# A change to a kernel

A Trainium2 kernel in raw Bass. Each change is traced through the code before it is run; then its result is given, and at the end why.

## The inputs

The reference program's inputs, by name, type and shape:

~~~text
x: float32 [128, 32, 128]
ctx_2048: float32 [128, 257, 256]
mask_BxS2_if0: int32 [128, 257]
L0_xattn_Wq: float32 [128, 1024]
L0_xattn_Wkv: float32 [256, 2048]
L0_xattn_null_kv: float32 [2, 64]
L0_xattn_Wout: float32 [1024, 128]
L0_xattn_ln_scale: float32 [128]
L0_xattn_ln_bias: float32 [128]
L0_attn_Wq: float32 [128, 128]
L0_attn_bq: float32 [128]
L0_attn_Wk: float32 [128, 128]
L0_attn_bk: float32 [128]
L0_attn_Wv: float32 [128, 128]
L0_attn_bv: float32 [128]
L0_attn_Wo: float32 [128, 128]
L0_attn_bo: float32 [128]
L0_attn_temperature: float32 []
L0_attn_landmark_idx: int32 [64]
L0_ffn_w_router: float32 [8, 128]
L0_ffn_w_up: float32 [8, 512, 128]
L0_ffn_b_up: float32 [8, 512]
L0_ffn_w_down: float32 [8, 128, 512]
L0_ffn_b_down: float32 [8, 128]
L1_xattn_W_in: float32 [128, 128]
L1_xattn_b_in: float32 [128]
L1_xattn_g_res: float32 [128]
L1_xattn_g_init: float32 [256]
L1_attn_in_proj_w: float32 [512, 128]
L1_attn_conv_weight: float32 [256, 4]
L1_attn_conv_bias: float32 [256]
L1_attn_A_log: float32 [16]
L1_attn_D: float32 [256]
L1_attn_delta_w: float32 [16, 256]
L1_attn_delta_b: float32 [16]
L1_attn_B_w: float32 [16, 256]
L1_attn_C_w: float32 [16, 256]
L1_attn_out_proj_w: float32 [128, 256]
L1_ffn_scale: float32 [128]
L1_ffn_gate_w: float32 [16, 128]
L1_ffn_gate_b: float32 [16]
L1_ffn_mlp1_w: float32 [16, 256, 128]
L1_ffn_mlp1_b: float32 [16, 256]
L1_ffn_mlp2_w: float32 [16, 128, 128]
L1_ffn_mlp2_b: float32 [16, 128]
L2_xattn_w_qkv: float32 [384, 128]
L2_xattn_w_proj: float32 [128, 128]
L2_xattn_b_proj: float32 [128]
L2_attn_ln1_w: float32 [128]
L2_attn_ln1_b: float32 [128]
L2_attn_ln2_w: float32 [128]
L2_attn_ln2_b: float32 [128]
L2_attn_Wr: float32 [128, 128]
L2_attn_Wk: float32 [128, 128]
L2_attn_Wv: float32 [128, 128]
L2_attn_Wo: float32 [128, 128]
L2_attn_decay: float32 [128]
L2_attn_u: float32 [128]
L2_attn_Wfk: float32 [512, 128]
L2_attn_Wfv: float32 [128, 512]
L2_attn_Wfr: float32 [128, 128]
L2_ffn_in_proj_w: float32 [384, 128]
L2_ffn_in_proj_b: float32 [384]
L2_ffn_out_w: float32 [128, 128]
L2_ffn_out_b: float32 [128]
L2_ffn_ln1_g: float32 [128]
L2_ffn_ln1_b: float32 [128]
L2_ffn_router_w: float32 [8, 128]
L2_ffn_router_b: float32 [8]
L2_ffn_w1: float32 [8, 128, 128]
L2_ffn_b1: float32 [8, 128]
L2_ffn_w2: float32 [8, 128, 128]
L2_ffn_b2: float32 [8, 128]
L2_ffn_ln2_g: float32 [128]
L2_ffn_ln2_b: float32 [128]
L3_xattn_W_in: float32 [128, 128]
L3_xattn_b_in: float32 [128]
L3_xattn_g_res: float32 [128]
L3_xattn_g_init: float32 [256]
L3_attn_W_qkv: float32 [384, 128]
L3_attn_W_out: float32 [128, 128]
L3_attn_b_out: float32 [128]
L3_attn_rel_emb: float32 [257, 16]
L3_ffn_W1: float32 [512, 128]
L3_ffn_b1: float32 [512]
L3_ffn_W2: float32 [128, 512]
L3_ffn_b2: float32 [128]
~~~

## The kernel

This version passes the check below. Parts that the changes do not touch are left out, as marked.

~~~python
from contextlib import ExitStack
import numpy as np
import concourse.bass as bass
from concourse import mybir
ALU = mybir.AluOpType
ACT = mybir.ActivationFunctionType
F32 = mybir.dt.float32
I32 = mybir.dt.int32
AX = mybir.AxisListType.X
ds = bass.ds
B, S, D = 128, 32, 128
TOK = B * S
P = 128
TILES = TOK // P
BT = P // S
CHUNK = 512
TC = CHUNK // P
CHUNKS = TOK // CHUNK
# ... lines 19 to 21 left out
H16 = 16
DH = 8
# ... lines 24 to 29 left out
    def __init__(self, eng, sem, base=0, per=None):
        self.eng, self.sem, self.base, self.per, self.n = eng, sem, base, per, 0
# ... lines 32 to 41 left out
    def sem(self, name):
        self.sems.append(self.nc.alloc_semaphore(name=name))
        return self.sems[-1]
# ... lines 45 to 59 left out
    def sb(name, shape, dt=F32):
        return ctx.enter_context(nc.sbuf_tensor(name, list(shape), dt))
# ... lines 62 to 64 left out
def bcast(ap, axis, n):
    ap = ap.unsqueeze(axis)
    shape = list(ap.shape)
    shape[axis] = n
    return ap.broadcast_to(shape)
def normalise(k, name, src, gain=None, bias=None, twice=False, keep=None,
# ... lines 71 to 73 left out
    PARTS = ((0, 20), (20, TILES))
    BANKS = 4
    with ctx:
        sb, ps = buffers(nc, ctx)
        stats = sb(f"{name}_stats", [P, TILES, 6])
        nmean = sb(f"{name}_nmean", [P, TILES])
        diff = sb(f"{name}_diff", [P, TILES])
        sums = sb(f"{name}_sums", [P, TILES])
        var = sb(f"{name}_var", [P, TILES])
        var2 = sb(f"{name}_var2", [P, 2, TILES])
        rstd = sb(f"{name}_rstd", [P, TILES])
        total = sb(f"{name}_total", [P, TILES])
        more = sb(f"{name}_more", [P, TILES])
        shift = sb(f"{name}_shift", [P, 2, TILES])
        expo = sb(f"{name}_expo", [P, TILES])
# ... lines 89 to 99 left out
        ready = k.sem(f"{name}_ready")
# ... lines 101 to 103 left out
        stored = [k.sem(f"{name}_stored{c}") for c in range(CHUNKS)]
# ... lines 105 to 109 left out
        both = twice and (keep is not None or residual)
# ... lines 111 to 309 left out
def mixture(k, norm, name, E, UT, dest, kind, wr, br, wu, bu, wd, bd):
# ... lines 311 to 313 left out
    N = E * UT
# ... lines 315 to 321 left out
        sb, ps = buffers(nc, ctx)
# ... lines 323 to 529 left out
def depool(k):
    nc = k.nc
    ctx = Stage(k)
    with ctx:
        sb, ps = buffers(nc, ctx)
# ... lines 535 to 548 left out
        patch = sb("dp_patch", [P, TILES, C])
        square = sb("dp_square", [P, 2, C])
        sumsq = sb("dp_sumsq", [P, TILES])
        expo = sb("dp_expo", [P, TILES])
        rms = sb("dp_rms", [P, TILES])
        hp = sb("dp_hp", [P, TILES * D])
# ... lines 555 to 576 left out
        with nc.Block() as block:
# ... lines 578 to 600 left out
            def _(act):
                act.wait_ge(patch_loaded, 16 * BT)
                for t in range(TILES):
# ... lines 604 to 618 left out
            def _(v):
# ... lines 620 to 632 left out
                v.wait_ge(squared, TILES)
# ... lines 634 to 636 left out
                for t in range(TILES):
# ... lines 638 to 642 left out
            def _(pe):
                pe.wait_ge(onehot_ready, 1)
                pe.wait_ge(hp_ready, TILES)
# ... lines 646 to 662 left out
        sb, ps = buffers(nc, ctx)
# ... lines 664 to 735 left out
        sb, ps = buffers(nc, ctx)
# ... lines 737 to 917 left out
def network(k, norm, name, wu, bu, wd, bd=None, wg=None, ternary=False):
    nc = k.nc
    N = 4
    ctx = Stage(k)
    with ctx:
        sb, ps = buffers(nc, ctx)
# ... lines 924 to 928 left out
        low = sb(f"{name}_low", [P, N * D])
# ... lines 930 to 967 left out
        with nc.Block() as block:
# ... lines 969 to 1029 left out
            def _(v):
                ln = Chain(v, link)
                if ternary:
                    v.wait_ge(loaded, LOADS * 16)
                    for j, w in enumerate((w_up, w_down)):
                        flat = w[:].rearrange("p n d -> p (n d)")
                        ln(v.tensor_scalar(low[:], flat, -1.0, None, ALU.mult))
                        ln(v.tensor_tensor(low[:], low[:], flat, ALU.max))
                        v.tensor_reduce(rowsum[:, j:j + 1], low[:], AX, ALU.add).then_inc(sums_ready, 1)
# ... lines 1039 to 1042 left out
                    for j, w in enumerate((w_up, w_down)):
                        flat = w[:].rearrange("p n d -> p (n d)")
                        ln(v.tensor_scalar(flat, flat, unit[:, j:j + 1], None, ALU.mult))
                        ln(v.tensor_scalar(low[:], flat, -0.5, None, ALU.is_lt))
                        ln(v.tensor_scalar(flat, flat, 0.5, None, ALU.is_gt))
                        v.tensor_tensor(flat, flat, low[:], ALU.subtract).then_inc(weights_ready, 1)
# ... lines 1049 to 1073 left out
def layer2_attn(k):
# ... lines 1075 to 1077 left out
    WAY = 2 * BC
    with ctx:
        sb, ps = buffers(nc, ctx)
# ... lines 1081 to 1087 left out
        kk = sb("r_kk", [P, WAY, S])
# ... lines 1089 to 1100 left out
        both = sb("r_both", [P, BC, S])
# ... lines 1102 to 1130 left out
        with nc.Block() as block:
# ... lines 1132 to 1151 left out
            def _(act):
# ... lines 1153 to 1155 left out
                def inputs(j, p):
# ... lines 1157 to 1159 left out
                    for f, to in ((1, kk[:]), (2, vv[:, p])):
# ... lines 1161 to 1164 left out
                    act.activation(uk[:], kk[:], ACT.Identity, bias=bonus[:]).then_inc(inputs_ready, 1)
# ... lines 1166 to 1188 left out
            def _(v):
# ... lines 1190 to 1201 left out
                def step(i, p, after, first=False):
                    ln = Chain(v, link, i * LINKS, LINKS)
                    v.wait_ge(inputs_ready, (i + 1) * 6)
                    ln(v.tensor_tensor_scan(pk[:].rearrange(flat), w_step[:].rearrange(flat), kk[:].rearrange(flat),
                                            -1e38, ALU.add, ALU.max))
                    ln(v.tensor_tensor(qq[:, :, 1:S], pk[:, :, 0:S - 1], uk[:, :, 1:S], ALU.max))
                    v.tensor_tensor(f2[:], kk[:], pk[:], ALU.subtract)
# ... lines 1209 to 1242 left out
def layer3_attn(k):
# ... lines 1244 to 1246 left out
    G = 4
    W = TC * G * S
    with ctx:
        sb, ps = buffers(nc, ctx)
# ... lines 1251 to 1255 left out
        own_head = sb("a_own_head", [P, G])
# ... lines 1257 to 1269 left out
        def fetch(sp):
            for to, name in ((w_qk, "L3_attn_w_qk"), (w_v, "L3_attn_w_v"), (w_out, "L3_attn_w_outT"),
                             (bias, "L3_attn_bias"), (own_head, "own_head"), (own_batch, "own_batch")):
# ... lines 1273 to 1285 left out
        vm_ready = k.sem("a_vm_ready")
        scores_done = k.sem("a_scores_done")
# ... lines 1288 to 1299 left out
        with nc.Block() as block:
            @block.tensor
            def _(pe):
                pe.wait_ge(loaded, 16 * 7)
                def scores(i):
# ... lines 1305 to 1315 left out
                    for r in range(G):
# ... lines 1317 to 1324 left out
                        mm.then_inc(scores_done, 1)
                def contexts(i):
                    pe.wait_ge(turned, i + 1)
                    pe.wait_ge(vm_ready, i + 1)
# ... lines 1329 to 1354 left out
            def _(act):
                def inputs(i):
# ... lines 1357 to 1359 left out
                    act.wait_ge(scores_done, i * G)
                    act.activation(qs[:], psA[:, 0], ACT.Copy, scale=DH ** -0.5).then_inc(q_ready, 1)
                    act.wait_ge(v_in, i + 1)
                    act.wait_ge(vm_ready, i)
# ... lines 1364 to 1385 left out
            def _(g):
                g.wait_ge(loaded, 16 * 7)
                with g.Fori(0, CHUNKS) as i:
# ... lines 1389 to 1395 left out
                    val.then_inc(vm_ready, 1)
            @block.vector
            def _(v):
                v.wait_ge(loaded, 16 * 7)
                def softmax(i):
                    ln = Chain(v, link, i * LINKS, LINKS)
                    v.wait_ge(k_in, i + 1)
                    v.wait_ge(scores_done, i * G)
                    v.tensor_tensor(km[:].rearrange("p t q j -> p q t j"),
                                    bcast(psA[:, 1].rearrange("p (t j) -> p t j", t=TC), 1, G),
                                    bcast(bcast(own_head[:], 2, TC), 3, P), ALU.mult).then_inc(k_ready, 1)
                    for r in range(G):
                        v.wait_ge(scores_done, i * G + r + 1)
# ... lines 1409 to 1439 left out
        sb, ps = buffers(nc, ctx)
# ... lines 1441 to 1489 left out
def batch_attention(k):
    nc = k.nc
    ctx = Stage(k)
    G = 4
    VS = 4
    HALF = H16 // 2
    with ctx:
        sb, ps = buffers(nc, ctx)
# ... lines 1498 to 1501 left out
        own_head = sb("b_own_head", [P, G])
        xs = sb("b_xs", [P, 2, P])
        qs = sb("b_qs", [P, 2, P])
        kk = sb("b_kk", [P, P])
# ... lines 1506 to 1514 left out
        def fetch(sp):
# ... lines 1516 to 1519 left out
            sp.dma_start(own_head[:], k.a["own_head"]).then_inc(loaded, 16)
# ... lines 1521 to 1536 left out
        scores_done = k.sem("b_scores_done")
# ... lines 1538 to 1545 left out
        with nc.Block() as block:
            @block.gpsimd
            def _(g):
                def tokens(s, slot, fresh):
                    if not fresh:
                        g.wait_ge(projected, s - 1)
                        g.nop(nofuse=True)
                    g.tensor_copy(xs[:, slot].unsqueeze(1), XTpos[:, ds(s, 1), :]).then_inc(xs_ready, 1)
                def keys(s, slot):
                    g.wait_ge(k_ready, s + 1)
                    g.nop(nofuse=True)
                    g.tensor_tensor(km[:, slot], bcast(kk[:], 1, G), bcast(own_head[:], 2, P), ALU.mult)\
# ... lines 1558 to 1564 left out
                tokens(0, 0, True)
                tokens(1, 1, True)
# ... lines 1567 to 1573 left out
                with g.Fori(0, S // VS - 1) as i:
                    for b in range(VS):
                        tokens(i * VS + b + 2, b % 2, False)
                        keys(i * VS + b + 2, b % 2)
                        values(i * VS + b + 2, (b + 2) % VS)
                for b in range(2):
                    tokens(S - 2 + b, b, False)
# ... lines 1581 to 1583 left out
            def _(pe):
# ... lines 1585 to 1595 left out
                def scores(s, slot, fresh):
# ... lines 1597 to 1604 left out
                    mm.then_inc(scores_done, 1)
# ... lines 1606 to 1647 left out
            def _(act):
                act.wait_ge(loaded, 80)
                act.wait_ge(consts_set, 2)
                def queries(s, slot, fresh):
# ... lines 1652 to 1657 left out
                    act.activation(kk[:], psA[:, P:2 * P], ACT.Identity, bias=b_k[:]).then_inc(k_ready, 1)
# ... lines 1659 to 1686 left out
            def _(v):
# ... lines 1688 to 1691 left out
                def maxima(s):
                    v.wait_ge(scores_done, s + 1)
# ... lines 1694 to 1724 left out
def layer2_xattn(k):
    nc = k.nc
    ctx = Stage(k)
    G = 4
# ... lines 1729 to 1735 left out
    with ctx:
        sb, ps = buffers(nc, ctx)
# ... lines 1738 to 1741 left out
        own_head = sb("x_own_head", [P, G])
# ... lines 1743 to 1758 left out
        def fetch(sp):
            for to, name in ((w_qk, "L2_xattn_w_qk"), (w_v, "L2_xattn_w_v"), (w_proj, "L2_xattn_w_projT"),
                             (own_head, "own_head")):
# ... lines 1762 to 1782 left out
        scores_done = k.sem("x_scores_done")
# ... lines 1784 to 1795 left out
        with nc.Block() as block:
            @block.sync
            def _(sp):
                sp.wait_ge(cleared, 2)
                def load(m, slot, fresh):
                    if not fresh:
                        sp.wait_ge(scores_done, (m - 1) * G * 2)
# ... lines 1803 to 1859 left out
            def _(pe):
# ... lines 1861 to 1873 left out
                def scores(i, h, b, first):
# ... lines 1875 to 1879 left out
                    for half in range(2):
# ... lines 1881 to 1887 left out
                        mm.then_inc(scores_done, 1)
# ... lines 1889 to 1970 left out
            def _(act):
                act.wait_ge(loaded, LOADS * 16)
                act.wait_ge(cleared, 2)
                def tokens(i, h, first):
                    if not first:
                        act.wait_ge(vself_in, (i - 1) * GROUPS)
                    act.activation(xs[:, h], k.XT[:, ds(i * CHUNK, CHUNK)], ACT.Copy).then_inc(xs_ready, 1)
# ... lines 1978 to 2007 left out
                def chunk(i, h, first, last):
                    for b in range(BC):
# ... lines 2010 to 2016 left out
                        if b == Q_AT - 4 and not last:
                            tokens(i + 1, 1 - h, first)
# ... lines 2019 to 2022 left out
                tokens(0, 0, True)
# ... lines 2024 to 2034 left out
            def _(v):
                v.wait_ge(loaded, LOADS * 16)
                v.wait_ge(cleared, 2)
                def queries(i, h, j, first):
                    v.wait_ge(q_ready, i + 1)
                    if not first:
                        v.wait_ge(scores_done, (i - 1) * BC * 2)
                    part = slice(j * G, (j + 1) * G)
                    v.tensor_tensor(qm[:, h, part].rearrange("p b q i -> p q b i"),
                                    bcast(qs[:].rearrange("p (b i) -> p b i", b=BC)[:, part], 1, G),
                                    bcast(bcast(own_head[:], 2, G), 3, S), ALU.mult).then_inc(qm_ready, 1)
                def maxima(n, b):
                    for half in range(2):
                        v.wait_ge(scores_done, n * 2 + half + 1)
# ... lines 2049 to 2056 left out
                def pick(n, c, first):
# ... lines 2058 to 2062 left out
                    v.tensor_tensor(om[:], psO[:].rearrange("p (q i) -> p q i", q=G),
                                    bcast(own_head[:], 2, S), ALU.mult).then_inc(masked, 1)
# ... lines 2065 to 2076 left out
                    for b in range(BC):
                        n = i * BC + b
                        q = b // G
                        maxima(n, b)
                        if not (first and b < 2):
                            copy(n - 2, (b - 2) % BC, first)
                        if b % G == OUT_AT and not (first and q == 0):
                            add(i + (1 if q else 0), i * GROUPS + q - 1)
                        if not (first and b < 3):
                            if (b - 3) % G == 0 and not (first and b < 2 * G + 3):
                                v.wait_ge(out_done, i * GROUPS + (b - 3) // G - 1)
                            pick(n - 3, (b - 3) % BC, first)
                        if Q_AT < b <= Q_AT + GROUPS and not last:
                            queries(i + 1, 1 - h, b - Q_AT - 1, first)
                        invert(n, b % SC)
                for j in range(GROUPS):
                    queries(0, 0, j, True)
                chunk(0, 0, True, False)
                with v.Fori(0, CHUNKS // 2 - 1) as i:
                    chunk(i * 2 + 1, 1, False, False)
                    chunk(i * 2 + 2, 0, False, False)
                chunk(CHUNKS - 1, 1, False, True)
                copy(B - 2, BC - 2, False)
                pick(B - 3, BC - 3, False)
                copy(B - 1, BC - 1, False)
                pick(B - 2, BC - 2, False)
                pick(B - 1, BC - 1, False)
                add(CHUNKS, NG - 1)
def layer0_attn(k):
    nc = k.nc
    G = 4
    V = DH + 1
    REG = 1e-6
    NL = 64
    k_dram = nc.dram_tensor("l_k_dram", (TILES, P, G, G * S), F32).ap()
    r_dram = nc.dram_tensor("l_r_dram", (B, S, H16 * V), F32).ap()
    y_dram = nc.dram_tensor("l_y_dram", (B, S, H16 * V), F32).ap()
    q_dram = nc.dram_tensor("l_q_dram", (CHUNKS, P, G * CHUNK), F32).ap()
    ctx = Stage(k)
    with ctx:
        sb, _ = buffers(nc, ctx)
        A = sb("l_A", [P, S, H16, S])
        kernel_matrices(k, q_dram, k_dram, A, r_dram)
        read = {"w_out": sb("y_w_out", [P, D]),
                "own_batch": sb("y_own_batch", [P, G]),
                "b_row": sb("y_b_row", [P, D]),
                "pt": sb("y_pt", [P, 2, G, TC, G, S])}
        loaded = k.sem("y_loaded")
        pt_loaded = [k.sem(f"y_pt{n}_loaded") for n in range(2)]
        def fetch(sp):
            sp.dma_start(read["w_out"][:], k.a["L0_attn_WoT"]).then_inc(loaded, 16)
            sp.dma_start(read["own_batch"][:], k.a["own_batch"]).then_inc(loaded, 16)
            sp.dma_start(read["b_row"][:], k.a["L0_attn_bo"].partition_broadcast(P)).then_inc(loaded, 16)
            for n in range(2):
                sp.dma_start(read["pt"][:, n].rearrange("p r t q i -> p (r t q i)"), q_dram[n])\
                    .then_inc(pt_loaded[n], 16)
        landmark_solve(k, A, r_dram, y_dram, REG, NL, fetch)
        landmark_read(k, q_dram, y_dram, read, loaded, pt_loaded)
def kernel_matrices(k, q_dram, k_dram, A, r_dram):
    nc = k.nc
    G = 4
    V = DH + 1
    ctx = Stage(k)
    with ctx:
        sb, ps = buffers(nc, ctx)
        w_kq = sb("l_w_kq", [P, 4, P])
        b_kq = sb("l_b_kq", [P, 4])
        b_kq2 = sb("l_b_kq2", [P, 4])
        w_tok = sb("l_w_tok", [P, 3 * D])
        b_tok = sb("l_b_tok", [P, 3 * D])
        own_head = sb("l_own_head", [P, G])
        own_batch = sb("l_own_batch", [P, G])
        temp = sb("l_temp", [P, 1])
        ninv = sb("l_ninv", [P, 1])
        kk = sb("l_kk", [P, 2, CHUNK])
        lk = sb("l_lk", [P, 4, CHUNK])
        rk = sb("l_rk", [P, 2, G, CHUNK])
        tok = sb("l_tok", [P, TC, 3 * D])
        sq = sb("l_sq", [P, TC, 2 * D])
        norm = sb("l_norm", [P, TC, 2, H16])
# ... lines 2157 to 2163 stand in the diff
                             (own_head, "own_head"), (own_batch, "own_batch")):
                sp.dma_start(to[:], k.a[name]).then_inc(loaded, 16)
            sp.dma_start(b_tok[:], k.a["L0_attn_b_tok"].partition_broadcast(P)).then_inc(loaded, 16)
            sp.dma_start(temp[:], k.a["L0_attn_temperature"].partition_broadcast(P)).then_inc(loaded, 16)
        normalise(k, "n0a", k.X, fetch=fetch)
        psA = ps("l_psA", [P, 2, CHUNK])
        psS = ps("l_psS", [P, G, CHUNK])
        psR = ps("l_psR", [P, 2, CHUNK])
        consts_set = k.sem("l_consts_set")
        in_done = k.sem("l_in_done")
        in_read = k.sem("l_in_read")
        kk_ready = k.sem("l_kk_ready")
        kk_squared = k.sem("l_kk_squared")
        tok_in = k.sem("l_tok_in")
# ... lines 2178 to 2184 stand in the diff
        dist_ready = k.sem("l_dist_ready")
        exp_k_done = k.sem("l_exp_k_done")
        exp_q_done = k.sem("l_exp_q_done")
        turned = k.sem("l_turned")
        temp_ready = k.sem("l_temp_ready")
        right_done = [k.sem(f"l_right{n}_done") for n in range(2)]
# ... lines 2191 to 2197 stand in the diff
        with nc.Block() as block:
            @block.sync
            def _(sp):
                def place(i):
                    sp.wait_ge(k_stored[i % 2], (i // 2 + 1) * TC * 16)
                    sp.dma_start(A[i * BC:(i + 1) * BC].rearrange("b i h j -> b (i h j)"),
                                 k_dram[i * TC:(i + 1) * TC].rearrange("t (b i) r c -> (t b) (i r c)", b=BT))\
                        .then_inc(k_placed, 16)
                for i in range(CHUNKS):
                    if i == CHUNKS - 1:
                        place(i - 1)
                    sp.wait_ge(exp_k_done, i + 1)
                    for t in range(TC):
# ... lines 2211 to 2231 stand in the diff
                    if f < 2 and i:
                        pe.wait_ge(tok_read, i * TC - 1 + f)
                    elif f >= 2:
                        pe.wait_ge(in_read, i * 4 + f - 1)
                    pe.matmul(psA[:, f % 2], w_kq[:, f], k.XT[:, i * CHUNK:(i + 1) * CHUNK],
                              start=True, stop=True).then_inc(in_done, 1)
                def project_tokens(i):
                    for t in range(TC):
                        at = i * CHUNK + t * P
                        if t < 2:
                            pe.wait_ge(in_read, i * 4 + t + 3)
                        else:
                            pe.wait_ge(tok_read, i * TC + t - 1)
                        pe.matmul(psA[:, t % 2, 0:3 * D], k.XT[:, at:at + P], w_tok[:],
                                  start=True, stop=True).then_inc(tok_in, 1)
                def distances(i, m):
                    pe.wait_ge(in_read, i * 4 + m * 2 + 2)
# ... lines 2249 to 2255 stand in the diff
                            for b in range(BT):
                                at = t * P + b * S
                                mm = pe.matmul(psS[b * S:(b + 1) * S, r, t * P:(t + 1) * P],
                                               lk[low:low + 64, m * 2 + r // 2, at:at + S],
                                               rk[low:low + 64, r // 2, :, at:at + S], start=True, stop=True)
                        mm.then_inc(scores_done, 1)
                def right_sides(i):
                    pe.wait_ge(exp_k_done, i + 1)
                    pe.wait_ge(vm_ready, i + 1)
                    for t in range(TC):
                        for half in range(2):
                            if i or t:
                                pe.wait_ge(right_read[half], i * TC + t)
                            for h in range(half * 8, half * 8 + 8):
                                mm = pe.matmul(psR[0:S, half, h % 8 * G * V:(h % 8 + 1) * G * V],
                                               dist[:, i % 2, h // G, t * G + h % G, :],
                                               vm[:, t, h].rearrange("p b d -> p (b d)"), start=True, stop=True)
                            mm.then_inc(right_done[half], 1)
                pe.wait_ge(loaded, 112)
                for f in range(4):
                    project(0, f)
                project_tokens(0)
                for f in range(2):
                    project(1, f)
                pe.wait_ge(consts_set, 4)
                for i in range(CHUNKS):
                    distances(i, 0)
                    distances(i, 1)
# ... lines 2284 to 2291 stand in the diff
            @block.scalar
            def _(act):
                def keys(i):
# ... lines 2295 to 2301 stand in the diff
                        act.wait_ge(scores_done, (i - 1) * 2 * G + (m + 1) * G)
                    for f in range(m * 2, m * 2 + 2):
                        act.wait_ge(in_done, i * 4 + f + 1)
                        for low in (0, 2 * S):
                            x = act.activation(lk[low:low + S, f], psA[low:low + S, f % 2], ACT.Identity,
                                               scale=-2.0, bias=b_kq2[low:low + S, f:f + 1])
                        x.then_inc(in_read, 1)
                def squares(i):
                    act.wait_ge(tok_read, (i + 1) * TC)
                    if i:
                        act.wait_ge(norm_ready, i)
                    act.activation(sq[:], tok[:, :, 0:2 * D], ACT.Square).then_inc(squared, 1)
                def exponentials(i, m):
                    act.wait_ge(dist_ready, i * 2 + m + 1)
                    act.activation(dist[:, slot(i, m)], dist[:, slot(i, m)], ACT.Exp, scale=ninv[:])\
# ... lines 2317 to 2327 stand in the diff
                act.wait_ge(consts_set, 4)
                keys(0)
                left(0, 0)
                left(0, 1)
                squares(0)
                for i in range(CHUNKS):
                    more = i + 1 < CHUNKS
                    if more:
                        keys(i + 1)
                        left(i + 1, 0)
                    exponentials(i, 0)
# ... lines 2339 to 2355 stand in the diff
                        for half in range(2):
                            g.wait_ge(right_done[half], i * TC)
                    for t in range(TC):
                        val = g.tensor_tensor(vm[:, t, :, :, 0:DH],
                                              bcast(tok[:, t, 2 * D:].rearrange("p (h d) -> p h d", d=DH), 2, G),
                                              bcast(bcast(own_batch[:], 1, H16), 3, DH), ALU.mult)
                    val.then_inc(vm_ready, 1)
# ... lines 2363 to 2369 stand in the diff
                v.wait_ge(loaded, 112)
                v.tensor_scalar(b_kq2[:], b_kq[:], -2.0, None, ALU.mult).then_inc(consts_set, 1)
                v.memset(lk[:], 1.0).then_inc(consts_set, 1)
                v.tensor_copy(vm[:, :, :, :, DH].rearrange("p t h b -> p (t h) b"),
                              bcast(own_batch[:], 1, TC * H16)).then_inc(consts_set, 1)
                v.reciprocal(temp[:], temp[:]).then_inc(temp_ready, 1)
# ... lines 2376 to 2390 stand in the diff
                        v.wait_ge(squared, i)
                    for t in range(TC):
                        v.wait_ge(tok_in, i * TC + t + 1)
                        v.tensor_tensor(tok[:, t], psA[:, t % 2, 0:3 * D], b_tok[:], ALU.add).then_inc(tok_read, 1)
                def norms(i):
                    v.wait_ge(squared, i + 1)
                    v.tensor_reduce(norm[:].rearrange("p t m h -> p t (m h)"),
                                    sq[:].rearrange("p t (h d) -> p t h d", d=DH), AX, ALU.add).then_inc(norm_ready, 1)
                    v.wait_ge(norm_ready, i + 1)
                def complete(i, m):
                    if m == 0 and i >= 2:
                        v.wait_ge(right_done[0], (i - 1) * TC)
                        v.wait_ge(right_done[1], (i - 1) * TC)
                        v.wait_ge(k_stored[i % 2], i // 2 * TC * 16)
                    if m == 1 and i:
                        v.wait_ge(turned, i)
                    for r in range(G):
                        v.wait_ge(scores_done, (i * 2 + m) * G + r + 1)
                        v.tensor_tensor(dist[:, slot(i, m), r].rearrange("p (t q) j -> p t q j", t=TC),
                                        psS[:, r].rearrange("p (t q j) -> p t q j", t=TC, q=G),
                                        bcast(norm[:, :, 1 - m, r * G:(r + 1) * G], 3, S), ALU.add)\
                            .then_inc(scores_read[r], 1)
                    v.wait_ge(scores_read[G - 1], i * 2 + m + 1)
                    v.tensor_scalar(dist[:, slot(i, m)], dist[:, slot(i, m)], 0.0, None, ALU.max)\
                        .then_inc(dist_ready, 1)
                def turn_queries(i):
                    v.wait_ge(exp_q_done, i + 1)
                    if i:
                        v.wait_ge(q_stored, i * 16)
                    v.transpose(turn[:].rearrange("p r w j -> p (r w j)"),
                                dist[:, 2].rearrange("p r w j -> p (r w j)")).then_inc(turned, 1)
                right_operand(0)
                tokens(0)
                norms(0)
                for i in range(CHUNKS):
                    more = i + 1 < CHUNKS
                    complete(i, 0)
# ... lines 2428 to 2436 stand in the diff
    V = DH + 1
    RUN = 4
    PART = 8
    ctx = Stage(k)
    with ctx:
        sb, ps = buffers(nc, ctx)
        rr = sb("s_rr", [P, S, H16, V])
        tmp = sb("s_tmp", [P, PART, H16, S])
        tmp_r = sb("s_tmp_r", [P, PART * 2, H16, V])
        col = sb("s_col", [P, H16, S])
        idx_i = sb("s_idx_i", [P, NL], I32)
        idx = sb("s_idx", [P, NL])
        wrap = sb("s_wrap", [P, NL])
        pos = sb("s_pos", [P, S])
        hit = sb("s_hit", [P, S, NL])
        cnt = sb("s_cnt", [P, S])
        land = sb("s_land", [P, S])
        land_i = sb("s_land_i", [P, S], I32)
        any_f = sb("s_any_f", [P, S // RUN])
        any_i = sb("s_any_i", [P, S // RUN], I32)
        diag = sb("s_diag", [P, S])
        piv = sb("s_piv", [P, H16])
        loaded = k.sem("s_loaded")
        rr_loaded = k.sem("s_rr_loaded")
        link = k.sem("s_link")
        solved = k.sem("s_solved")
        stored = k.sem("s_stored")
        with nc.Block() as block:
            @block.sync
            def _(sp):
                sp.dma_start(idx_i[:], k.a["L0_attn_landmark_idx"].partition_broadcast(P)).then_inc(loaded, 16)
                sp.dma_start(pos[:], k.a["pos"].partition_broadcast(P)).then_inc(loaded, 16)
                sp.dma_start(rr[:].rearrange("p i h d -> p i (h d)"), r_dram).then_inc(rr_loaded, 16)
                fetch(sp)
                sp.wait_ge(solved, 1)
                sp.dma_start(y_dram, rr[:].rearrange("p i h d -> p i (h d)")).then_inc(stored, 16)
                sp.wait_ge(stored, 16)
            @block.vector
            def _(v):
                ln = Chain(v, link)
                v.wait_ge(loaded, 32)
                ln(v.tensor_copy(idx[:], idx_i[:]))
                ln(v.tensor_scalar(wrap[:], idx[:], 0.0, float(S), ALU.is_lt, ALU.mult))
                ln(v.tensor_tensor(idx[:], idx[:], wrap[:], ALU.add))
                ln(v.tensor_scalar(idx[:], idx[:], 0.0, float(S - 1), ALU.max, ALU.min))
                ln(v.tensor_tensor(hit[:], bcast(idx[:], 1, S), bcast(pos[:], 2, NL), ALU.is_equal))
                ln(v.tensor_reduce(cnt[:], hit[:], AX, ALU.add))
                ln(v.tensor_scalar(land[:], cnt[:], 1.0, None, ALU.min))
                ln(v.tensor_scalar(cnt[:], cnt[:], 1.0, None, ALU.max))
                ln(v.reciprocal(diag[:], cnt[:]))
                ln(v.tensor_scalar(diag[:], diag[:], REG, None, ALU.mult))
                ln(v.tensor_copy(land_i[:], land[:]))
                ln(v.tensor_reduce(any_f[:], land[:].rearrange("p (m n) -> p m n", n=RUN), AX, ALU.max))
                ln(v.tensor_copy(any_i[:], any_f[:]))
                v.wait_ge(rr_loaded, 16)
                def eliminate(n):
                    W = S - n - 1
                    ln(v.tensor_scalar(piv[:], A[:, n, :, n], diag[:, n:n + 1], None, ALU.add))
                    ln(v.reciprocal(piv[:], piv[:]))
                    ln(v.tensor_tensor(rr[:, n], rr[:, n], bcast(piv[:], 2, V), ALU.mult))
                    if W == 0:
                        return
                    ln(v.tensor_copy(col[:, :, n + 1:S], A[:, n, :, n + 1:S]))
                    ln(v.tensor_tensor(A[:, n, :, n + 1:S], A[:, n, :, n + 1:S], bcast(piv[:], 2, W), ALU.mult))
                    for lo in range(n + 1, S, PART):
                        hi = min(S, lo + PART)
                        part = tmp[:, 0:hi - lo, :, lo:S]
                        by = bcast(col[:, :, lo:hi].rearrange("p h i -> p i h"), 3, S - lo)
                        ln(v.tensor_tensor(part, by, bcast(A[:, n, :, lo:S], 1, hi - lo), ALU.mult))
                        ln(v.tensor_tensor(A[:, lo:hi, :, lo:S], A[:, lo:hi, :, lo:S], part, ALU.subtract))
                    for lo in range(n + 1, S, 2 * PART):
                        hi = min(S, lo + 2 * PART)
                        part = tmp_r[:, 0:hi - lo]
                        by = bcast(col[:, :, lo:hi].rearrange("p h i -> p i h"), 3, V)
                        ln(v.tensor_tensor(part, by, bcast(rr[:, n], 1, hi - lo), ALU.mult))
                        ln(v.tensor_tensor(rr[:, lo:hi], rr[:, lo:hi], part, ALU.subtract))
                def substitute(n):
                    for lo in range(0, n, 2 * PART):
                        hi = min(n, lo + 2 * PART)
                        part = tmp_r[:, 0:hi - lo]
                        ln(v.tensor_tensor(part, bcast(A[:, lo:hi, :, n], 3, V), bcast(rr[:, n], 1, hi - lo), ALU.mult))
# ... lines 2518 to 2525 left out
                def run(step, tokens):
                    for n in tokens:
# ... lines 2528 to 2533 left out
                v.tensor_tensor(rr[:], rr[:], bcast(bcast(land[:], 2, H16), 3, V), ALU.mult).then_inc(solved, 1)
def landmark_read(k, q_dram, y_dram, read, loaded, pt_loaded):
    nc = k.nc
    G = 4
    V = DH + 1
    ctx = Stage(k)
    with ctx:
        sb, ps = buffers(nc, ctx)
        w_out, own_batch, b_row, pt = read["w_out"], read["own_batch"], read["b_row"], read["pt"]
        yy = sb("y_yy", [P, TC, H16, V])
        ym = sb("y_ym", [P, TC, H16, G, V])
# ... lines 2545 to 2560 left out
        with nc.Block() as block:
# ... lines 2562 to 2580 left out
            def _(g):
                g.wait_ge(loaded, 48)
                for i in range(CHUNKS):
                    for t in range(TC):
# ... lines 2585 to 2587 left out
                        g.tensor_tensor(ym[:, t], bcast(yy[:, t], 2, G), bcast(bcast(own_batch[:], 1, H16), 3, V),
                                        ALU.mult).then_inc(ym_ready, 1)
            @block.tensor
            def _(pe):
                pe.wait_ge(loaded, 48)
                def context(i, t):
# ... lines 2594 to 2598 left out
                    for h in range(H16):
                        mm = pe.matmul(psO[0:S, t % 2, h // 8, h % 8 * G * V:(h % 8 + 1) * G * V],
# ... lines 2601 to 2636 left out
            def _(v):
                v.wait_ge(loaded, 48)
                ln = Chain(v, link)
                def divide(i, t):
                    v.wait_ge(context_done, i * TC + t + 1)
                    view = psO[0:S, t % 2, :, 0:8 * G * V].rearrange("p f (h b d) -> p f h b d", h=8, b=G)
# ... lines 2643 to 2672 left out
        sb, ps = buffers(nc, ctx)
# ... lines 2674 to 2688 left out
        sb, ps = buffers(nc, ctx)
# ... lines 2690 to 2774 left out
def context_attention(k, w, w256_dram, nv_dram, att):
    nc = k.nc
    G = 4
# ... lines 2778 to 2786 left out
    with ctx:
        sb, ps = buffers(nc, ctx)
# ... lines 2789 to 2791 left out
        nt = sb("c_nt", [P, 4, TILES * 4])
        nnull = sb("c_nnull", [P, BT, TILES * 4])
# ... lines 2794 to 2819 left out
        scores_done = k.sem("c_scores_done")
# ... lines 2821 to 2828 left out
        pt_ready = [k.sem(f"c_pt{t}_ready") for t in range(2)]
# ... lines 2830 to 2836 left out
        with nc.Block() as block:
            @block.sync
            def _(sp):
                def load(p, slot, fresh):
                    if not fresh:
                        sp.wait_ge(scores_done, (p - 1) * 4)
# ... lines 2843 to 2925 left out
            def _(pe):
                for t in range(TILES):
# ... lines 2928 to 2936 left out
                def scores(i, b, first):
# ... lines 2938 to 2945 left out
                    for r in range(G):
# ... lines 2947 to 2950 left out
                        if r % 2:
                            mm.then_inc(scores_done, 1)
# ... lines 2953 to 3081 left out
            def _(v):
# ... lines 3083 to 3087 left out
                def maxima(i, b):
                    n = i * NB + b
                    for two in range(2):
                        v.wait_ge(scores_done, n * 2 + two + 1)
# ... lines 3092 to 3140 left out
def program(nc, args, out, phases=None):
    ctx = ExitStack()
    with ctx:
        k = Core(nc, ctx, args)
        def sb(name, shape, dt=F32):
            return ctx.enter_context(nc.sbuf_tensor(name, list(shape), dt))
# ... lines 3147 to 3151 left out
        with nc.Block() as block:
            @block.sync
            def _(sp):
                sp.dma_start(k.X[:].rearrange("p (t d) -> p t d", t=TILES),
# ... lines 3156 to 3164 left out
        with nc.Block() as block:
            @block.sync
            def _(sp):
                sp.dma_start(out.rearrange("(t p) d -> p t d", p=P),
                             k.X[:].rearrange("p (t d) -> p t d", t=TILES)).then_inc(x_out, 16)
# ... lines 3170 to 3184 left out
        sb, ps = buffers(nc, ctx)
# ... lines 3186 to 3424 left out
def layout(inp):
# ... lines 3426 to 3502 left out
    a["own_head"] = (part[:, None] // DH % 4 == np.arange(4)).astype(np.float32)
# ... lines 3504 to 3523 left out
~~~

## The check

Each version is built for the chip and then run in the instruction-level simulator with its race detector on. The run must end, and the outputs must be finite and agree with the reference within bounds. A version can fail by a data race, a semaphore race, a deadlock, NaN or inf, wrong values, a read of memory that it has not written, or a refusal by the build. The simulator fills memory that was never written with NaN and refuses most reads of bytes that still belong to an earlier tile. The race detector takes semaphore waits and drains, with what follows from them, as order. Queue order serves between TensorE's matmuls and transposes, except in the row-tile case below; on another engine it does not order a compute instruction's write after an earlier compute instruction's read, whatever the distance. It also counts as data races, when nothing orders them, two engines on one PSUM bank and 32-partition quadrant, reads included; two matmuls from different row tiles of one tiling mode into one bank and quadrant; and two Pool instructions in which different Q7 cores both read or both write the same 16 partitions, the cores being counted from each operand's start partition. A wait on an engine's compute instruction covers its earlier compute instructions. Most reads of SBUF or PSUM bytes last written under another tensor's name are refused, padding included.

## Change 1, to the kernel above

~~~diff
--- before.py
+++ after.py
@@ -2157,7 +2157,7 @@
         dist = sb("l_dist", [P, 3, G, TC * G, S])
         turn = sb("l_turn", [P, G, TC * G, S])
         vm = sb("l_vm", [P, TC, H16, G, V])
-        rb = sb("l_rb", [S, 2, G, H16, V])
+        rb = sb("l_rb", [S, TC, G, H16, V])
         loaded = k.sem("l_loaded")
         def fetch(sp):
             for to, name in ((w_kq, "L0_attn_w_kq"), (b_kq, "L0_attn_b_kq"), (w_tok, "L0_attn_w_tok"),
@@ -2178,7 +2178,7 @@
         tok_read = k.sem("l_tok_read")
         squared = k.sem("l_squared")
         norm_ready = k.sem("l_norm_ready")
-        rk_ready = [k.sem(f"l_rk{f}_ready") for f in range(2)]
+        rk_ready = k.sem("l_rk_ready")
         vm_ready = k.sem("l_vm_ready")
         scores_done = k.sem("l_scores_done")
         scores_read = [k.sem(f"l_scores{r}_read") for r in range(G)]
@@ -2191,7 +2191,7 @@
         right_read = [k.sem(f"l_right{n}_read") for n in range(2)]
         k_stored = [k.sem(f"l_k{n}_stored") for n in range(2)]
         k_placed = k.sem("l_k_placed")
-        r_stored = [k.sem(f"l_r{n}_stored") for n in range(2)]
+        r_stored = [k.sem(f"l_r{t}_stored") for t in range(TC)]
         q_stored = k.sem("l_q_stored")
         def slot(i, m):
             return 2 if m else i % 2
@@ -2211,21 +2211,21 @@
                         sp.dma_start(k_dram[i * TC + t],
                                      dist[:, i % 2, :, t * G:(t + 1) * G, :].rearrange("p r q j -> p r (q j)"))\
                             .then_inc(k_stored[i % 2], 16)
-                    if 0 < i < CHUNKS - 1:
-                        place(i - 1)
                     if i == CHUNKS - 1:
                         place(i)
                     for t in range(TC):
                         for half in range(2):
                             sp.wait_ge(right_read[half], i * TC + t + 1)
                         sp.dma_start(r_dram[(i * TC + t) * BT:(i * TC + t + 1) * BT].rearrange("b i c -> i b c"),
-                                     rb[:, t % 2].rearrange("p b h d -> p b (h d)")).then_inc(r_stored[t % 2], 16)
+                                     rb[:, t].rearrange("p b h d -> p b (h d)")).then_inc(r_stored[t], 16)
+                    if 0 < i < CHUNKS - 1:
+                        place(i - 1)
                     sp.wait_ge(turned, i + 1)
                     sp.dma_start(q_dram[i], turn[:].rearrange("p r w j -> p (r w j)")).then_inc(q_stored, 16)
                 sp.wait_ge(q_stored, 16 * CHUNKS)
                 sp.wait_ge(k_placed, 16 * CHUNKS)
-                for half in range(2):
-                    sp.wait_ge(r_stored[half], 16 * TILES // 2)
+                for t in range(TC):
+                    sp.wait_ge(r_stored[t], 16 * CHUNKS)
             @block.tensor
             def _(pe):
                 def project(i, f):
@@ -2249,7 +2249,7 @@
                     for r in range(G):
                         low = r % 2 * 64
                         if r % 2 == 0:
-                            pe.wait_ge(rk_ready[r // 2], i + 1)
+                            pe.wait_ge(rk_ready, i * 2 + r // 2 + 1)
                         if i or m:
                             pe.wait_ge(scores_read[r], i * 2 + m)
                         for t in range(TC):
@@ -2284,8 +2284,9 @@
                     if i + 1 < CHUNKS:
                         for f in range(2, 4):
                             project(i + 1, f)
+                    right_sides(i)
+                    if i + 1 < CHUNKS:
                         project_tokens(i + 1)
-                    right_sides(i)
                     if i + 2 < CHUNKS:
                         for f in range(2):
                             project(i + 2, f)
@@ -2295,7 +2296,7 @@
                     for f in range(2):
                         act.wait_ge(in_done, i * 4 + f + 1)
                         if i:
-                            act.wait_ge(rk_ready[f], i)
+                            act.wait_ge(rk_ready, i * 2)
                         act.activation(kk[:, f], psA[:, f], ACT.Identity, bias=b_kq[:, f:f + 1]).then_inc(kk_ready, 1)
                 def left(i, m):
                     if i:
@@ -2317,11 +2318,11 @@
                         .then_inc(exp_q_done if m else exp_k_done, 1)
                 def right_sides(i):
                     for t in range(TC):
-                        if i or t >= 2:
-                            act.wait_ge(r_stored[t % 2], (i * (TC // 2) + t // 2) * 16)
+                        if i:
+                            act.wait_ge(r_stored[t], i * 16)
                         for half in range(2):
                             act.wait_ge(right_done[half], i * TC + t + 1)
-                            act.activation(rb[:, t % 2, :, half * 8:half * 8 + 8].rearrange("p b h d -> p h b d"),
+                            act.activation(rb[:, t, :, half * 8:half * 8 + 8].rearrange("p b h d -> p h b d"),
                                            psR[0:S, half, 0:8 * G * V].rearrange("p (h b d) -> p h b d", h=8, b=G),
                                            ACT.Copy).then_inc(right_read[half], 1)
                 act.wait_ge(loaded, 112)
@@ -2339,17 +2340,18 @@
                     if more:
                         left(i + 1, 1)
                     exponentials(i, 1)
+                    right_sides(i)
                     if more:
                         squares(i + 1)
-                    right_sides(i)
             @block.gpsimd
             def _(g):
-                def spread_keys(i):
-                    g.wait_ge(kk_squared, (i + 1) * 2)
+                def square_keys(i):
                     if i:
-                        g.wait_ge(scores_done, i * 2 * G)
-                    g.tensor_tensor(rk[:, 1], bcast(kk[:, 1], 1, G), bcast(own_head[:], 2, CHUNK), ALU.mult)\
-                        .then_inc(rk_ready[1], 1)
+                        g.wait_ge(vm_ready, i)
+                    g.wait_ge(kk_ready, (i + 1) * 2)
+                    for low in (S, 3 * S):
+                        g.tensor_tensor(kk[low:low + S], kk[low:low + S], kk[low:low + S], ALU.mult)\
+                            .then_inc(kk_squared, 1)
                 def mask_values(i):
                     g.wait_ge(tok_read, (i + 1) * TC)
                     if i:
@@ -2363,7 +2365,7 @@
                 g.wait_ge(consts_set, 4)
                 g.wait_ge(loaded, 112)
                 for i in range(CHUNKS):
-                    spread_keys(i)
+                    square_keys(i)
                     mask_values(i)
             @block.vector
             def _(v):
@@ -2376,15 +2378,12 @@
                 v.wait_ge(temp_ready, 1)
                 v.tensor_scalar(ninv[:], temp[:], -1.0, None, ALU.mult).then_inc(consts_set, 1)
                 def right_operand(i):
-                    v.wait_ge(kk_ready, (i + 1) * 2)
-                    for low in (S, 3 * S):
-                        v.tensor_tensor(kk[low:low + S], kk[low:low + S], kk[low:low + S], ALU.mult)\
-                            .then_inc(kk_squared, 1)
                     if i:
                         v.wait_ge(scores_done, i * 2 * G)
                     v.wait_ge(kk_squared, (i + 1) * 2)
-                    v.tensor_tensor(rk[:, 0], bcast(kk[:, 0], 1, G), bcast(own_head[:], 2, CHUNK), ALU.mult)\
-                        .then_inc(rk_ready[0], 1)
+                    for f in range(2):
+                        v.tensor_tensor(rk[:, f], bcast(kk[:, f], 1, G), bcast(own_head[:], 2, CHUNK), ALU.mult)\
+                            .then_inc(rk_ready, 1)
                 def tokens(i):
                     if i:
                         v.wait_ge(vm_ready, i)
@@ -2428,9 +2427,9 @@
                     complete(i, 1)
                     if more:
                         right_operand(i + 1)
-                        tokens(i + 1)
                     turn_queries(i)
                     if more:
+                        tokens(i + 1)
                         norms(i + 1)
 def landmark_solve(k, A, r_dram, y_dram, REG, NL, fetch):
     nc = k.nc
~~~

### Trace

1. The diff, in order.
- `rb`: `[S, 2, G, H16, V]` becomes `[S, TC, ...]`.
- `rk_ready`: a list of two becomes one semaphore.
- `r_stored`: two become `TC` = 4.
- SP: `place(i - 1)` for 0 < i < 7 moves behind the r stores; r stores use `rb[:, t]`, `r_stored[t]`; the final waits change.
- PE `distances`: waits `rk_ready` at `i * 2 + r // 2 + 1`. PE loop: `right_sides(i)` goes ahead of `project_tokens(i + 1)`.
- ACT `keys`: waits `rk_ready` at `i * 2`. ACT `right_sides`: new slots and wait. ACT loop: `right_sides(i)` ahead of `squares(i + 1)`.
- Pool: `spread_keys` becomes `square_keys`, in place on `kk` rows 32-63 and 96-127.
- Vector: `right_operand` loses the squares and makes both `rk` halves; `tokens(i + 1)` goes behind `turn_queries(i)`.

2. Space. One `rb` slot is 4·16·9·4 = 2304 bytes, so growth is 4608. Printed tensors live here: A 65536; kernel_matrices 95816 with the new `rb` (w_kq 2048, w_tok and b_tok 3072, kk 4096, lk 8192, rk 16384, tok 6144, sq 4096, norm 512, dist 24576, turn 8192, vm 9216, rb 9216, small 72); X and XT at 16384 each. That is 194120 of about 212992. `normalise` runs inside with buffers on left-out lines 89-99, so the total cannot be formed and no overflow is shown. PSUM is unchanged: psA 2, psS 4, psR 2 banks.

3. Do the `rk_ready` counts fit? `right_operand(i)` increments twice, f=0 then f=1, both on Vector. `distances(0, m)` waits 1 before r=0 and 2 before r=2; i=3 waits 7 and 8; i=7 waits 15 and 16. r=0,1 read `rk[:, 0]`, r=2,3 read half 1, so each read follows its write. Total 16.

4. `kk` as a chain. ACT `keys(i)` writes all partitions, `kk_ready` 2(i+1). Pool waits `g.wait_ge(kk_ready, (i + 1) * 2)`. Vector waits `v.wait_ge(kk_squared, (i + 1) * 2)`. The removed Vector wait on `kk_ready` is carried transitively through Pool, unsquared rows 0-31 and 64-95 included. Rewriting: `keys(1)` waits `rk_ready` 2, `keys(7)` waits 14; both Vector reads of the preceding chunk are then complete, and Pool's squares earlier still. The chain closes in both directions.

5. Overwriting `rk`: both halves are now written after `v.wait_ge(scores_done, i * 2 * G)`, 8 for i=1 and 56 for i=7, which covers every matmul of the chunk before. `own_head` is covered by Vector's `loaded` wait of 112.

6. Is the Pool operation legal, and do its cores clash? It is an SBUF fp32 `tensor_tensor` on 32 partitions, no PSUM. With cores counted from start partition, cores 0 and 1 handle 32-63 in the first square and 96-127 in the second: disjoint. `mask_values` starts at partition 0, so cores 2, 3, 6 and 7 take those rows. The Trainium skill, "GPSIMD Engine Reference", says successive Pool instructions are no barrier between cores, so order is needed even if the tensors differ.
 Squares to mask: `g.wait_ge(tok_read, (i + 1) * TC)` needs `tokens(i)`, which Vector issues behind `right_operand(i)` and its `kk_squared` wait. For i=0 the calls are `right_operand(0)`, `tokens(0)`; later, `right_operand(i + 1)`, `turn_queries(i)`, `tokens(i + 1)`. Both squares are finished by then.
 Mask to the next squares: `g.wait_ge(vm_ready, i)`, with the increment on the last t, covering the earlier ones. Both directions are ordered.

7. `rb` and `r_stored`. i=0: ACT writes slots 0-3 without waiting, all fresh. i=1: waits 16 on each, one DMA. i=7: waits 112. SP stores slot t only after `right_read[0]` and `[1]` reach i*4+t+1, so both head halves are present. The next DMA on a given semaphore cannot start before ACT passes its wait, so only one is in flight per semaphore, as "DMA: Bandwidth & Descriptors" asks. Final waits are 16*8 = 128 from 8 stores each.

8. `place`. i=1..6 places 0..5, and i=7 places 6 then 7; `k_placed` reaches 128. The wait for `place(i - 1)` names the other parity of `k_stored` from the stores just issued in trip i: i=3 waits `k_stored[0]` ≥ 128 after chunks 0 and 2. No later increment can be under way on that semaphore. Closed.

9. Could the PE reordering deadlock? Trip i=0: distances need `rk_ready` 1, 2 and `in_read` 2, 4. `project(1, 2)` needs `in_read` 5 from `left(1, 0)`, itself behind `keys(1)` (`rk_ready` 2, `in_done` 6); `project(1, 0..1)` was issued before the loop, after `tok_read` 3 and 4. `right_sides(0)` needs `exp_k_done` 1 and `vm_ready` 1, and ACT's psR reads. ACT reaches them after `left(1, 1)` (`in_done` 8, already issued by PE) and `exponentials(0, 1)` (`dist_ready` 2 from Vector). None of those needs `project_tokens(1)`.
 Vector next: `right_operand(1)` needs `kk_squared` 4, so Pool needs `vm_ready` 1, from chunk-0 tokens only. `turn_queries(0)` needs `exp_q_done` 1. Then `tokens(1)` needs `project_tokens(1)`, behind `right_sides(0)`, whose ACT reader does not wait for `tokens(1)` since `squares(1)` now follows it. `project(2, 0)` waits `tok_read` 7, from `tokens(1)`.

10. Middle trip i=3: Pool `mask_values(3)` needs `right_done` 12 from `right_sides(2)`, already passed; `square_keys(4)` waits `vm_ready` 4; Vector's `turn_queries(3)` needs `q_stored` 48, which SP issues after r stores of chunk 2 and `place(1)`. ACT `right_sides(3)` needs `r_stored` 48, from SP trip 2. No cycle. At i=7 no project or tokens remain; `turn_queries(7)` follows `complete(7, 1)` and SP drains.

11. psA conflicts after the reorder: `project_tokens(i + 1)` t=0,1 wait `in_read` (i+1)*4+3 and +4, both left reads of f=2,3; t=2,3 wait the prior token reads. `project(i + 2, 0)` waits `tok_read` (i+2)*4-1, which covers t=2, the last bank 0 reader; f=1 covers t=3. psR retains `right_read`. No engine pair is left open.

12. Other reused buffers. `tok`: `tokens(i + 1)` needs `vm_ready` i+1 and `squared` i+1, both readers. `sq`: `norm_ready`. `norm`: `norms(i + 1)` waits `squared` i+2, whose ACT instruction follows the `dist_ready` 2i+2 wait, hence the `complete(i, 1)` reads. `dist[:, i % 2]`: `complete(i, 0)` waits `right_done` (i-1)*4 and `k_stored`. `dist[:, 2]`: `turned`. `vm`: `right_done` i*4. All hold.

13. Weighing: no printed line gives a race, cycle, unwritten read or changed arithmetic. The riskiest access is Pool's squaring of `kk` at start partitions 32 and 96 beside `mask_values`; `g.wait_ge(vm_ready, i)` and the `tok_read` wait close it. What remains is SBUF space behind left-out `normalise` buffers. The forecast is that the check passes.

Verdict before the run: it passes the check (chance of passing: 88 in 100).

### Result

The version passed the check.

## Why change 1 passed

A near version failed with a data race:

~~~text
RaceCondition: Serialization hazard (Pool instruction with Q7 core 2 reading SBUF partitions 32-47 then Pool instruction with Q7 core 0 reading SBUF partitions 32-47): the earlier instruction is Pool instruction #194 and engine Pool is only synchronized with Pool instructions through #190 when the current instruction issues; two Q7 cores both reading, or both writing, the same 16 SBUF partitions at the same time can corrupt data and hang the Pool engine (seen on trn2 hardware). Make the Pool engine wait for the earlier instruction's completion before it issues the current one.
Earlier instruction:
[cut]
~~~

From that version to this one:

~~~diff
--- before.py
+++ after.py
@@ -2347,4 +2347,6 @@
             def _(g):
                 def square_keys(i):
+                    if i:
+                        g.wait_ge(vm_ready, i)
                     g.wait_ge(kk_ready, (i + 1) * 2)
                     for low in (S, 3 * S):
~~~

The riskiest place is Pool, where `square_keys(i)` follows `mask_values(i - 1)`. The masks start at partition 0, so core 2 serves rows 32-47. The first square starts at partition 32, so core 0 serves those rows. The line `g.wait_ge(vm_ready, i)` keeps them apart: `val.then_inc(vm_ready, 1)` sits on the last mask of a chunk, and a wait on it covers the earlier ones.

The near version lacked only that `if i:` wait. Its message names core 2 then core 0, both reading 32-47, with Pool synchronized only through #190 while the earlier instruction is #194. The pair is likely a mask and the next chunk's first square. The remaining wait, `kk_ready`, does not help: ACT's `keys(i + 1)` depends on `in_done`, `rk_ready` and the `right_sides(i - 1)` before it, so it proves `vm_ready` i but not i + 1.

In the other direction, `tok_read` orders the squares before the masks, because Vector's `tokens(i)` follows its `kk_squared` wait. The two squares share no partitions.

The deciding rule, that two cores must not both read the same 16 partitions unordered, comes from the message and the stated check. The Trainium skill's GPSIMD page adds that consecutive Pool instructions are no barrier between cores.

On a chip. No chip run of this version is shown, and a pass in the simulator leaves that open.

The trace in hindsight. Step 6 decided it: it found the start-partition core change and closed both directions with `vm_ready` and `tok_read`, which is what the near version's failure confirms for the first. Recounting agrees, among others: `rk_ready` ends at 16, each `r_stored` and `k_placed` at 128, and the printed SBUF total is 194120 bytes.

In step 6 the skill page supports only the missing barrier and the stale read; the both-reading case rests on the check and the message. Step 2 left open the buffers on left-out `normalise` lines; the pass settles that the build found space.

To carry over. When partition-sliced work moves to Pool beside full-height Pool work, count the cores from each operand's start partition and find, in both directions and across the loop's back step, a wait that covers the other instruction's completion, even when the tensors differ.
